# A change to a kernel

A Trainium2 kernel in Tile for eight cores. Each change is traced through the code before it is run; then its result is given, and at the end why.

## The inputs

From the reference program:

~~~python
kernel_name = 'mk_xattn_ffn_d1_seqx_r4_842b16'
~~~

The reference program's inputs, by name, type and shape, before any split over the cores:

~~~text
x: bfloat16 [8, 512, 256]
ctx_1024: bfloat16 [8, 512, 256]
L0_xattn_wq: bfloat16 [256, 256]
L0_xattn_bq: bfloat16 [256]
L0_xattn_wk: bfloat16 [256, 256]
L0_xattn_bk: bfloat16 [256]
L0_xattn_wv: bfloat16 [256, 256]
L0_xattn_bv: bfloat16 [256]
L0_xattn_wo: bfloat16 [256, 256]
L0_xattn_bo: bfloat16 [256]
L0_ffn_Wg: bfloat16 [256, 8]
L0_ffn_bg: bfloat16 [8]
L0_ffn_W1: bfloat16 [8, 256, 512]
L0_ffn_b1: bfloat16 [8, 512]
L0_ffn_W2: bfloat16 [8, 512, 256]
L0_ffn_b2: bfloat16 [8, 256]
~~~

## The kernel

This version passes the check below. Lines that stand in the diff are not repeated here, as marked.

~~~python
import ml_dtypes
import numpy as np
import concourse.bass as bass
import concourse.tile as tile
from concourse import mybir
BF = mybir.dt.bfloat16
F32 = mybir.dt.float32
# ... lines 8 to 122 stand in the diff
                for o in range(2):
                    nc.tensor.transpose(pt[:, kb, o * 128 : (o + 1) * 128], w_sb[k][:, o, kb * 128 : (kb + 1) * 128], ident)
            if k in "qk":
                o_ap, i_ap = dst[:, :, :, 0:16], pt[:].rearrange("p k (h d) -> p k h d", d=16)
            else:
                o_ap, i_ap = dst[:], pt[:]
            if eng is nc.scalar:
# ... lines 130 to 163 stand in the diff
                for kb in range(2):
                    nc.tensor.matmul(p_[:, ti, :], lhsT=ctxT[:, kb, t * 128 : (t + 1) * 128], rhs=wvT[:, kb, :], start=kb == 0, stop=kb == 1)
            nc.vector.tensor_tensor(
                out=vaug[:, 2 * t2 : 2 * t2 + 2, :, 0:16],
                in0=p_[:].rearrange("p t (h d) -> p t h d", d=16),
# ... lines 169 to 193 stand in the diff
            for qb in range(4):
                for g in range(4):
                    for j in range(4):
                        p_ = psM((128, T))
                        nc.tensor.matmul(
                            p_[:], lhsT=qT[32 * j : 32 * j + 32, g, qb * 128 : (qb + 1) * 128],
                            rhs=kT[32 * j : 32 * j + 32, g, :], start=True, stop=True,
                        )
                        nc.vector.tensor_reduce(out=mneg[:, qb, j, g : g + 1], in_=p_[:], axis=AX.X, op=ALU.max)
            nc.vector.tensor_scalar(out=mnb[:], in0=mneg[:], scalar1=-1.0, scalar2=None, op0=ALU.mult)
            for j in range(4):
                p_ = psM((4, T), BF)
                for qb in range(4):
                    nc.tensor.transpose(p_[:, qb * 128 : (qb + 1) * 128], mnb[:, qb, j, :], ident)
                mT = wk.tile([4, T], BF, name="mT")
# ... lines 209 to 346 stand in the diff
~~~

## The check

Each version is built for the chip and then run in the instruction-level simulator with its race detector on. The run must end, and the outputs must be finite and agree with the reference within bounds. A version can fail by a data race, a semaphore race, a deadlock, NaN or inf, wrong values, a read of memory that it has not written, or a refusal by the build. The simulator fills memory that was never written with NaN and refuses most reads of bytes that still belong to an earlier tile. Tile gives a tile its slot at its first write; tiles of one tag take their slots in the order in which the code first writes them, while other ready work may be reordered; a deadlock over slots is found when the kernel is built.

## Change 1, to the kernel above

~~~diff
--- before.py
+++ after.py
@@ -8,115 +8,114 @@
 ACT = mybir.ActivationFunctionType
 ALU = mybir.AluOpType
 AX = mybir.AxisListType
+ET = mybir.EngineType
 NH, DH, D, T, E, HID = 16, 16, 256, 512, 8, 512
-NCH = 2
-QC = T // NCH
-NQB = QC // 128
+NC = 4
 SAFE = 64.0
 def input_shard_spec():
     ax = ("core_a", "core_b", "hbm")
     return {"x": (ax, None, None), "ctx_1024": (ax, None, None)}
 def _consts():
-    c = np.zeros((128, 128 + 64), np.float32)
+    c = np.zeros((128, 128 + 128 + 128), np.float32)
     c[:, :128] = np.eye(128)
-    for g in range(4):
-        for j in range(4):
-            c[32 * j : 32 * j + 16, 128 + g * 16 + 4 * g + j] = 1.0
+    for j in range(4):
+        c[32 * j + 16, 128 + 32 * j : 128 + 32 * j + 32] = 1.0
+        for g in range(4):
+            c[32 * j : 32 * j + 16, 256 + 32 * g + j] = 1.0
     return c.astype(ml_dtypes.bfloat16)
 def kernel(tc: tile.TileContext, ins: dict, outs: list) -> None:
     nc = tc.nc
     out = outs[0]
     consts_d = nc.inline_tensor(_consts(), name="kconsts")
     nc.scalar.preload_act_table_set("natural_log_exp_and_others")
+    gd = [nc.dram_tensor(f"gdram{c}", [E, 128], BF) for c in range(NC)]
     with (
         tc.sbuf_pool(name="res", bufs=1) as res,
         tc.sbuf_pool(name="pt", bufs=6) as ptp,
         tc.sbuf_pool(name="wk", bufs=2) as wk,
         tc.psum_pool(name="ps", bufs=2) as ps,
+        tc.manual_schedule(engines={ET.PE, ET.Activation}),
     ):
         def psS(dt=F32, shape=(128, 2, 512)):
-            return ps.tile(list(shape), dt, tag="s", name="s")
+            return ps.tile(list(shape), dt, tag="s", name="s", bufs=3)
         def psM(shape, dt=F32):
-            return ps.tile(list(shape), dt, tag="m", name="m")
+            return ps.tile(list(shape), dt, tag="m", name="m", bufs=2)
         x_sb = res.tile([128, 4, D], BF, name="x_sb")
         ctx_sb = res.tile([128, 4, D], BF, name="ctx_sb")
         w_sb = {k: res.tile([128, 2, D], BF, name="w_" + k) for k in "qkvo"}
-        cst = res.tile([128, 192], BF, name="cst")
+        cst = res.tile([128, 384], BF, name="cst")
         b1r = res.tile([32, 128], BF, name="b1r")
         bqr = res.tile([4, 128], BF, name="bqr")
         bkr = res.tile([4, 128], BF, name="bkr")
         bv_bc = res.tile([128, D], BF, name="bv_bc")
-        bo_bc = res.tile([128, D], BF, name="bo_bc")
         bg_bc = res.tile([128, E], BF, name="bg_bc")
         wg_sb = res.tile([128, 2, E], BF, name="wg_sb")
-        b2_sb = res.tile([E, D], BF, name="b2_sb")
+        b2_sb = res.tile([128, D], BF, name="b2_sb")
         w1_sb = res.tile([128, 2 * E, HID], BF, name="w1_sb")
         w2_sb = res.tile([128, 4 * E, D], BF, name="w2_sb")
-        ident = cst[:, 0:128]
-        nc.sync.dma_start(out=ctx_sb[:], in_=ins["ctx_1024"][0].rearrange("(t p) d -> p t d", p=128))
-        nc.scalar.dma_start(out=x_sb[:], in_=ins["x"][0].rearrange("(t p) d -> p t d", p=128))
-        nc.gpsimd.dma_start(out=cst[:], in_=consts_d[:, :])
+        wqT = res.tile([128, 2, NH, 32], BF, name="wqT")
+        wkT = res.tile([128, 2, NH, 32], BF, name="wkT")
+        wvT = res.tile([128, 2, D], BF, name="wvT")
+        wop = res.tile([128, 2, NH, 32], BF, name="wop")
+        woT = res.tile([128, 4, D], BF, name="woT")
+        vaug = res.tile([128, 4, NH, 32], BF, name="vaug")
+        qT = res.tile([128, 4, T], BF, name="qT")
+        kT = res.tile([128, 4, T], BF, name="kT")
+        ident, sel, blk = cst[:, 0:128], cst[:, 128:256], cst[:, 256:384]
+        xv = ins["x"][0].rearrange("(t p) d -> p t d", p=128)
         def wload(eng, k):
             eng.dma_start(out=w_sb[k][:], in_=ins["L0_xattn_w" + k].rearrange("(o p) i -> p o i", p=128))
-        wload(nc.sync, "k")
-        wload(nc.scalar, "q")
-        wload(nc.sync, "v")
         nc.gpsimd.memset(bqr[:], 0.0)
         nc.gpsimd.memset(bkr[:], 0.0)
         nc.gpsimd.memset(bkr[:].rearrange("g (j d) -> g j d", d=32)[:, :, 16:17], 1.0)
+        nc.scalar.dma_start(out=x_sb[:, 0:1, :], in_=xv[:, 0:1, :])
+        nc.sync.dma_start(out=cst[:], in_=consts_d[:, :])
+        nc.sync.dma_start(out=ctx_sb[:], in_=ins["ctx_1024"][0].rearrange("(t p) d -> p t d", p=128))
+        wload(nc.scalar, "k")
+        wload(nc.sync, "q")
         nc.gpsimd.dma_start(out=bqr[:].rearrange("g (j d) -> g j d", d=32)[:, :, 0:16], in_=ins["L0_xattn_bq"].rearrange("(g j d) -> g j d", g=4, j=4))
         nc.gpsimd.dma_start(out=bkr[:].rearrange("g (j d) -> g j d", d=32)[:, :, 0:16], in_=ins["L0_xattn_bk"].rearrange("(g j d) -> g j d", g=4, j=4))
+        wload(nc.scalar, "v")
+        nc.sync.dma_start(out=x_sb[:, 1:4, :], in_=xv[:, 1:4, :])
+        nc.gpsimd.dma_start(out=bv_bc[:], in_=ins["L0_xattn_bv"][:].partition_broadcast(128))
         nc.sync.dma_start(out=b1r[:], in_=ins["L0_ffn_b1"].rearrange("e (h p) -> (e h) p", p=128))
-        nc.gpsimd.dma_start(out=bv_bc[:], in_=ins["L0_xattn_bv"][:].partition_broadcast(128))
         wload(nc.sync, "o")
-        nc.gpsimd.dma_start(out=bo_bc[:], in_=ins["L0_xattn_bo"][:].partition_broadcast(128))
         nc.gpsimd.dma_start(out=bg_bc[:], in_=ins["L0_ffn_bg"][:].partition_broadcast(128))
         nc.sync.dma_start(out=wg_sb[:], in_=ins["L0_ffn_Wg"].rearrange("(k p) e -> p k e", p=128))
-        nc.sync.dma_start(out=b2_sb[:], in_=ins["L0_ffn_b2"][:, :])
         w1v = ins["L0_ffn_W1"].rearrange("e (k p) h -> p (e k) h", p=128)
         w2v = ins["L0_ffn_W2"].rearrange("e (h p) d -> p (e h) d", p=128)
         for i in range(2):
             nc.sync.dma_start(out=w1_sb[:, 8 * i : 8 * i + 8, :], in_=w1v[:, 8 * i : 8 * i + 8, :])
+        for i in range(2):
             nc.sync.dma_start(out=w2_sb[:, 16 * i : 16 * i + 16, :], in_=w2v[:, 16 * i : 16 * i + 16, :])
-        wqT = res.tile([128, 2, NH, 32], BF, name="wqT")
-        wkT = res.tile([128, 2, NH, 32], BF, name="wkT")
-        wvT = res.tile([128, 2, D], BF, name="wvT")
-        woT = res.tile([128, 2, D], BF, name="woT")
-        vaug = res.tile([128, 4, NH, 17], BF, name="vaug")
-        nc.gpsimd.memset(wkT[:], 0.0)
+        cpw = res.tile([128, 8], F32, name="cpw")
+        cex = res.tile([128, 8], F32, name="cex")
+        iot = res.tile([128, E], F32, name="iot")
+        onec = res.tile([128, 1], BF, name="onec")
+        gTs = res.tile([128, NC, 128], BF, name="gTs")
+        gpad = res.tile([128, NC, 128], BF, name="gpad")
+        nc.vector.memset(wkT[:], 0.0)
+        nc.vector.memset(cpw[:], -0.5)
         nc.gpsimd.memset(wqT[:], 0.0)
-        nc.gpsimd.memset(vaug[:, :, :, 16:17], 1.0)
-        def layernorm(src, nb, tagp):
-            st = wk.tile([128, nb, 6], F32, name="st" + tagp)
-            mv = wk.tile([128, nb, 2], F32, name="mv" + tagp)
-            rs = wk.tile([128, nb], F32, name="rs" + tagp)
-            xn = wk.tile([128, nb, D], BF, name="xn" + tagp)
-            for b in range(nb):
-                nc.vector.bn_stats(out=st[:, b, :], in_=src[:, b, :])
-            for b in range(nb):
-                nc.vector.bn_aggr(out=mv[:, b, :], in_=st[:, b, :])
-            ve = wk.tile([128, nb], F32, name="ve" + tagp)
-            nc.vector.tensor_scalar(out=ve[:], in0=mv[:, :, 1], scalar1=1e-5, scalar2=None, op0=ALU.add)
-            nc.scalar.activation(out=rs[:], in_=ve[:], func=ACT.Ln)
-            nc.scalar.activation(out=rs[:], in_=rs[:], func=ACT.Exp, scale=-0.5)
-            for b in range(nb):
-                nc.vector.tensor_scalar(
-                    out=xn[:, b, :], in0=src[:, b, :], scalar1=mv[:, b, 0:1], scalar2=rs[:, b : b + 1],
-                    op0=ALU.subtract, op1=ALU.mult,
-                )
-            return xn
-        def transpose_tok(src, nb, eng, name, pool):
-            dst = pool.tile([128, 2, nb * 128], BF, name=name)
-            pt = psM((128, 2, nb * 128), BF)
-            for k in range(2):
-                for b in range(nb):
-                    nc.tensor.transpose(pt[:, k, b * 128 : (b + 1) * 128], src[:, b, k * 128 : (k + 1) * 128], ident)
-            if eng is nc.scalar:
-                nc.scalar.copy(out=dst[:], in_=pt[:])
-            else:
-                nc.vector.tensor_copy(out=dst[:], in_=pt[:])
-            return dst
-        ctxT = transpose_tok(ctx_sb, 4, nc.scalar, "ctxT", res)
+        nc.gpsimd.memset(vaug[:, :, :, 16:32], 1.0)
+        nc.gpsimd.memset(wop[:], 0.0)
+        nc.gpsimd.memset(cex[:], float(np.e))
+        nc.gpsimd.memset(b2_sb[:], 0.0)
+        nc.gpsimd.memset(gpad[:], 0.0)
+        nc.gpsimd.memset(onec[:], 1.0)
+        for e in range(E):
+            nc.gpsimd.memset(iot[:, e : e + 1], float(e))
+        nc.sync.dma_start(out=b2_sb[0:E, :], in_=ins["L0_ffn_b2"][:, :])
+        def ln_rows(src, dst, tg):
+            st = wk.tile([128, 6], F32, name="st" + tg)
+            mv = wk.tile([128, 2], F32, name="mv" + tg)
+            ve = wk.tile([128, 1], F32, name="ve" + tg)
+            rs = wk.tile([128, 1], F32, name="rs" + tg)
+            nc.vector.bn_stats(out=st[:], in_=src)
+            nc.vector.bn_aggr(out=mv[:], in_=st[:])
+            nc.vector.tensor_scalar(out=ve[:], in0=mv[:, 1:2], scalar1=1e-5, scalar2=None, op0=ALU.add)
+            nc.gpsimd.tensor_tensor(out=rs[:], in0=ve[:], in1=cpw[:, 0:1], op=ALU.pow)
+            nc.vector.tensor_scalar(out=dst, in0=src, scalar1=mv[:, 0:1], scalar2=rs[:, 0:1], op0=ALU.subtract, op1=ALU.mult)
         def wtrans(k, dst, eng):
             pt = psM((128, 2, D), BF)
             for kb in range(2):
@@ -130,34 +129,35 @@
                 nc.scalar.copy(out=o_ap, in_=i_ap)
             else:
                 nc.vector.tensor_copy(out=o_ap, in_=i_ap)
-        wtrans("k", wkT, nc.scalar)
-        xn = layernorm(x_sb, 4, "1")
-        wtrans("q", wqT, nc.scalar)
-        wtrans("v", wvT, nc.scalar)
-        bpt = psM((128, 40), BF)
-        nc.tensor.transpose(bpt[:, 0:32], b1r[:], ident[0:32, 0:32])
-        nc.tensor.transpose(bpt[:, 32:36], bqr[:], ident[0:4, 0:4])
-        nc.tensor.transpose(bpt[:, 36:40], bkr[:], ident[0:4, 0:4])
+        xn = res.tile([128, 4, D], BF, name="xn")
+        xnT = res.tile([128, 2, T], BF, name="xnT")
+        ctxT = res.tile([128, 2, T], BF, name="ctxT")
         bT = res.tile([128, 40], F32, name="bT")
-        nc.vector.tensor_copy(out=bT[:], in_=bpt[:])
-        xnT = transpose_tok(xn, 4, nc.vector, "xnT", res)
-        qT = res.tile([128, 4, T], BF, name="qT")
-        kT = res.tile([128, 4, T], BF, name="kT")
-        def qkproj(wT, src, dst, boff):
-            wv_ = wT[:].rearrange("p k h d -> p k (h d)")
-            for g2 in range(2):
-                p_ = psS()
-                for gi in range(2):
-                    g = 2 * g2 + gi
-                    for kb in range(2):
-                        nc.tensor.matmul(p_[:, gi, :], lhsT=wv_[:, kb, g * 128 : (g + 1) * 128], rhs=src[:, kb, :], start=kb == 0, stop=kb == 1)
-                    if gi == 0:
-                        nc.vector.tensor_scalar(out=dst[:, g, :], in0=p_[:, gi, :], scalar1=bT[:, boff + g : boff + g + 1], scalar2=None, op0=ALU.add)
-                    else:
-                        nc.scalar.activation(out=dst[:, g, :], in_=p_[:, gi, :], func=ACT.Identity, bias=bT[:, boff + g : boff + g + 1])
-        qkproj(wkT, ctxT, kT, 36)
-        qkproj(wqT, xnT, qT, 32)
-        for t2 in range(2):
+        wqv = wqT[:].rearrange("p k h d -> p k (h d)")
+        wkv = wkT[:].rearrange("p k h d -> p k (h d)")
+        def q_trans(c):
+            pt = psM((128, 2, 128), BF)
+            for k in range(2):
+                nc.tensor.transpose(pt[:, k, :], xn[:, c, k * 128 : (k + 1) * 128], ident)
+            nc.vector.tensor_copy(out=xnT[:, :, c * 128 : (c + 1) * 128], in_=pt[:])
+        def q_proj(c):
+            p_ = psM((128, 4, 128))
+            for g in range(4):
+                for kb in range(2):
+                    nc.tensor.matmul(p_[:, g, :], lhsT=wqv[:, kb, g * 128 : (g + 1) * 128], rhs=xnT[:, kb, c * 128 : (c + 1) * 128], start=kb == 0, stop=kb == 1)
+            nc.vector.tensor_tensor(
+                out=qT[:, :, c * 128 : (c + 1) * 128], in0=p_[:],
+                in1=bT[:, 32:36].rearrange("p (g o) -> p g o", o=1).to_broadcast([128, 4, 128]), op=ALU.add,
+            )
+        def k_proj(g, eng):
+            p_ = psM((128, T))
+            for kb in range(2):
+                nc.tensor.matmul(p_[:], lhsT=wkv[:, kb, g * 128 : (g + 1) * 128], rhs=ctxT[:, kb, :], start=kb == 0, stop=kb == 1)
+            if eng is nc.vector:
+                nc.vector.tensor_scalar(out=kT[:, g, :], in0=p_[:], scalar1=bT[:, 36 + g : 37 + g], scalar2=None, op0=ALU.add)
+            else:
+                nc.scalar.activation(out=kT[:, g, :], in_=p_[:], func=ACT.Identity, bias=bT[:, 36 + g : 37 + g])
+        def v_proj(t2):
             p_ = psM((128, 2, D))
             for ti in range(2):
                 t = 2 * t2 + ti
@@ -169,25 +169,207 @@
                 in1=bv_bc[:].rearrange("p (o h d) -> p o h d", o=1, d=16).to_broadcast([128, 2, NH, DH]),
                 op=ALU.add,
             )
-        wtrans("o", woT, nc.vector)
+        def bias_trans():
+            bpt = psM((128, 40), BF)
+            nc.tensor.transpose(bpt[:, 32:36], bqr[:], ident[0:4, 0:4])
+            nc.tensor.transpose(bpt[:, 36:40], bkr[:], ident[0:4, 0:4])
+            nc.tensor.transpose(bpt[:, 0:32], b1r[:], ident[0:32, 0:32])
+            nc.vector.tensor_copy(out=bT[:], in_=bpt[:])
+        def wo_prep():
+            for o in range(2):
+                pt = psM((128, 4, 128), BF)
+                for g in range(4):
+                    nc.tensor.transpose(pt[:, g, :], wop[:, o, 4 * g : 4 * g + 4, :].rearrange("p h d -> p (h d)"), ident)
+                nc.vector.tensor_copy(out=woT[:, :, o * 128 : (o + 1) * 128], in_=pt[:])
+            nc.sync.dma_start(out=woT[16:17, 0, :], in_=ins["L0_xattn_bo"].rearrange("(o d) -> o d", o=1))
+        def S(i):
+            c, g = divmod(i, 4)
+            ss = [psS(), psS()]
+            for kb in range(4):
+                for j in range(4):
+                    nc.tensor.matmul(
+                        ss[j // 2][:, j % 2, kb * 128 : (kb + 1) * 128],
+                        lhsT=kT[32 * j : 32 * j + 32, g, kb * 128 : (kb + 1) * 128],
+                        rhs=qT[32 * j : 32 * j + 32, g, c * 128 : (c + 1) * 128],
+                        start=True, stop=True,
+                    )
+            return ss
+        def EXP(s_):
+            pt = ptp.tile([128, 2, 4, 128], BF, name="pt")
+            nc.scalar.activation(out=pt[:].rearrange("p a b q -> p a (b q)"), in_=s_[:], func=ACT.Exp, scale=0.25)
+            return pt
+        U = [res.tile([128, 4, 128], BF, name=f"U{c}") for c in range(NC)]
+        def PV(i, pts):
+            c, g = divmod(i, 4)
+            pv = psM((128, 128))
+            for kb in range(4):
+                for j in range(4):
+                    nc.tensor.matmul(
+                        pv[32 * j : 32 * j + 32, :], lhsT=vaug[:, kb, 4 * g + j, :], rhs=pts[j // 2][:, j % 2, kb, :],
+                        start=kb == 0, stop=kb == 3,
+                    )
+            nc.vector.tensor_copy(out=U[c][:, g, :], in_=pv[:])
+        x1 = [res.tile([128, D], F32, name=f"x1_{c}") for c in range(NC)]
+        xn2T = [res.tile([128, 2, 128], BF, name=f"xn2T{c}") for c in range(NC)]
+        ha = [res.tile([128, E, 4, 128], BF, name=f"ha{c}") for c in range(NC)]
+        G = [res.tile([128, E, 128], BF, name=f"G{c}") for c in range(NC)]
+        attnT = [res.tile([128, 4, 128], BF, name=f"attnT{c}") for c in range(NC)]
+        xn2 = [res.tile([128, D], BF, name=f"xn2_{c}") for c in range(NC)]
+        def ch_sel(c):
+            z = psM((128, 512))
+            nc.tensor.matmul(z[:], lhsT=sel, rhs=U[c][:].rearrange("p g q -> p (g q)"), start=True, stop=True)
+            rz = wk.tile([128, 512], BF, name="rz")
+            with nc.allow_low_precision("softmax scale"):
+                nc.vector.reciprocal(out=rz[:], in_=z[:])
+            nc.vector.tensor_tensor(out=attnT[c][:].rearrange("p g q -> p (g q)"), in0=U[c][:].rearrange("p g q -> p (g q)"), in1=rz[:], op=ALU.mult)
+        def ch_out(c):
+            p_ = psM((128, D))
+            for g in range(4):
+                nc.tensor.matmul(p_[:], lhsT=attnT[c][:, g, :], rhs=woT[:, g, :], start=g == 0, stop=g == 3)
+            nc.vector.tensor_tensor(out=x1[c][:], in0=p_[:], in1=x_sb[:, c, :], op=ALU.add)
+            ln_rows(x1[c][:], xn2[c][:], "2")
+        def ch_tr(c):
+            pt = psM((128, 2, 128), BF)
+            for k in range(2):
+                nc.tensor.transpose(pt[:, k, :], xn2[c][:, k * 128 : (k + 1) * 128], ident)
+            nc.vector.tensor_copy(out=xn2T[c][:], in_=pt[:])
+        def ch_lg(c):
+            lg = psM((128, E))
+            for kb in range(2):
+                nc.tensor.matmul(lg[:], lhsT=xn2T[c][:, kb, :], rhs=wg_sb[:, kb, :], start=kb == 0, stop=kb == 1)
+            z = wk.tile([128, E], F32, name="z")
+            nc.vector.tensor_tensor(out=z[:], in0=lg[:], in1=bg_bc[:], op=ALU.add)
+            m8 = wk.tile([128, 8], F32, name="m8")
+            ix = wk.tile([128, 8], mybir.dt.uint32, name="ix")
+            nc.vector.max(out=m8[:], in_=z[:])
+            nc.vector.max_index(out=ix[:], in_max=m8[:], in_values=z[:])
+            P = nc.gpsimd
+            zs = wk.tile([128, E], F32, name="zs")
+            P.tensor_scalar(out=zs[:], in0=z[:], scalar1=m8[:, 0:1], scalar2=0.2, op0=ALU.subtract, op1=ALU.mult)
+            pr = wk.tile([128, E], F32, name="pr")
+            P.tensor_tensor(out=pr[:], in0=cex[:], in1=zs[:], op=ALU.pow)
+            ixf = wk.tile([128, 2], F32, name="ixf")
+            P.tensor_copy(out=ixf[:], in_=ix[:, 0:2])
+            mk = wk.tile([128, E], F32, name="mk")
+            mk2 = wk.tile([128, E], F32, name="mk2")
+            P.tensor_scalar(out=mk[:], in0=iot[:], scalar1=ixf[:, 0:1], scalar2=None, op0=ALU.is_equal)
+            P.tensor_scalar(out=mk2[:], in0=iot[:], scalar1=ixf[:, 1:2], scalar2=None, op0=ALU.is_equal)
+            P.tensor_tensor(out=mk[:], in0=mk[:], in1=mk2[:], op=ALU.add)
+            ssum = wk.tile([128, 1], F32, name="ssum")
+            nc.vector.tensor_reduce(out=ssum[:], in_=pr[:], axis=AX.X, op=ALU.add)
+            pm = wk.tile([128, E], F32, name="pm")
+            P.tensor_tensor(out=pm[:], in0=pr[:], in1=mk[:], op=ALU.mult)
+            den = wk.tile([128, 1], F32, name="den")
+            nc.vector.tensor_reduce(out=den[:], in_=pm[:], axis=AX.X, op=ALU.add)
+            nc.vector.scalar_tensor_tensor(out=den[:], in0=ssum[:], scalar=1e-9, in1=den[:], op0=ALU.mult, op1=ALU.add)
+            nc.vector.reciprocal(out=den[:], in_=den[:])
+            nc.vector.tensor_scalar(out=gpad[:, c, 0:E], in0=pm[:], scalar1=den[:, 0:1], scalar2=None, op0=ALU.mult)
+        def ch_gt(c):
+            gp = psM((128, 128), BF)
+            nc.tensor.transpose(gp[:], gpad[:, c, :], ident)
+            nc.vector.tensor_copy(out=gTs[:, c, :], in_=gp[:])
+            nc.sync.dma_start(out=gd[c][:, :], in_=gTs[0:E, c, :])
+            nc.sync.dma_start(out=G[c][:], in_=gd[c][:, :].partition_broadcast(128))
+        def w1_unit(c, e, pool):
+            hp = pool((128, 4, 128)) if pool is psM else psS()[:, 0, :].rearrange("p (h q) -> p h q", h=4)
+            for hb in range(4):
+                for kb in range(2):
+                    nc.tensor.matmul(hp[:, hb, :], lhsT=w1_sb[:, 2 * e + kb, hb * 128 : (hb + 1) * 128], rhs=xn2T[c][:, kb, :], start=kb == 0, stop=kb == 1)
+            nc.vector.tensor_tensor(
+                out=ha[c][:, e], in0=hp[:] if pool is psM else hp,
+                in1=bT[:, 4 * e : 4 * e + 4].rearrange("p (h o) -> p h o", o=1).to_broadcast([128, 4, 128]), op=ALU.add,
+            )
         sq = res.tile([128, 2, 4, T], BF, name="sq")
-        nc.gpsimd.tensor_tensor(out=sq[:, 0], in0=qT[:], in1=qT[:], op=ALU.mult)
-        nc.vector.tensor_tensor(out=sq[:, 1], in0=kT[:], in1=kT[:], op=ALU.mult)
-        n2 = psS()
-        for i in range(2):
+        def guard_sq():
+            nc.gpsimd.tensor_tensor(out=sq[:, 1], in0=kT[:], in1=kT[:], op=ALU.mult)
+            nc.gpsimd.tensor_tensor(out=sq[:, 0], in0=qT[:], in1=qT[:], op=ALU.mult)
+        mxt = res.tile([128, 2], F32, name="mxt")
+        def guard_n2(i):
+            n2 = psM((128, T))
             for g in range(4):
-                nc.tensor.matmul(n2[0:16, i, :], lhsT=cst[:, 128 + 16 * g : 144 + 16 * g], rhs=sq[:, i, g, :], start=g == 0, stop=g == 3)
-        mx = res.tile([16, 2], F32, name="mx")
-        nc.vector.tensor_reduce(out=mx[:], in_=n2[0:16], axis=AX.X, op=ALU.max)
-        fl = res.tile([16, 1], BF, name="fl")
-        nc.vector.tensor_scalar(out=fl[:], in0=mx[:, 0:1], scalar1=mx[:, 1:2], scalar2=float((4 * SAFE) ** 2), op0=ALU.mult, op1=ALU.is_gt)
-        ones = res.tile([16, 1], BF, name="ones")
-        nc.vector.memset(ones[:], 1.0)
-        fp = psM((1, 1))
-        nc.tensor.matmul(fp[:], lhsT=fl[:], rhs=ones[:], start=True, stop=True)
+                nc.tensor.matmul(n2[32 * g : 32 * g + 32, :], lhsT=blk[:, 32 * g : 32 * g + 32], rhs=sq[:, i, g, :], start=True, stop=True)
+            nc.vector.tensor_reduce(out=mxt[:, i : i + 1], in_=n2[:], axis=AX.X, op=ALU.max)
         fi = res.tile([1, 1], mybir.dt.int32, name="fi")
-        nc.vector.tensor_copy(out=fi[:], in_=fp[:])
-        flag = nc.values_load(fi[0:1, 0:1], min_val=0, max_val=16)
+        def guard_flag():
+            fl = res.tile([128, 1], BF, name="fl")
+            nc.vector.tensor_scalar(out=fl[:], in0=mxt[:, 0:1], scalar1=mxt[:, 1:2], scalar2=float((4 * SAFE) ** 2), op0=ALU.mult, op1=ALU.is_gt)
+            fp = psM((1, 1))
+            nc.tensor.matmul(fp[:], lhsT=fl[:], rhs=onec[:], start=True, stop=True)
+            nc.vector.tensor_copy(out=fi[:], in_=fp[:])
+        wtrans("k", wkT, nc.scalar)
+        for t2 in range(2):
+            pt = psS(BF, (128, 2, 256))
+            for k in range(2):
+                for b in range(2):
+                    nc.tensor.transpose(pt[:, k, b * 128 : (b + 1) * 128], ctx_sb[:, 2 * t2 + b, k * 128 : (k + 1) * 128], ident)
+            if t2 == 0:
+                nc.scalar.copy(out=ctxT[:, :, 0:256], in_=pt[:])
+            else:
+                nc.vector.tensor_copy(out=ctxT[:, :, 256:512], in_=pt[:])
+        ln_rows(x_sb[:, 0, :], xn[:, 0, :], "1")
+        wtrans("q", wqT, nc.scalar)
+        bias_trans()
+        q_trans(0)
+        k_proj(0, nc.scalar)
+        q_proj(0)
+        nxt = S(0)
+        wtrans("v", wvT, nc.vector)
+        k_proj(1, nc.vector)
+        for c in range(1, 4):
+            ln_rows(x_sb[:, c, :], xn[:, c, :], "1")
+        nc.gpsimd.tensor_copy(out=wop[:, :, :, 0:16], in_=w_sb["o"][:].rearrange("p o (h d) -> p o h d", d=16))
+        body = {}
+        def at(i, *fs):
+            body.setdefault(i, []).extend(fs)
+        at(0, lambda: v_proj(0), lambda: v_proj(1), lambda: k_proj(2, nc.vector))
+        at(1, lambda: k_proj(3, nc.vector), lambda: q_trans(1))
+        at(2, lambda: q_proj(1), lambda: q_trans(2))
+        at(3, lambda: q_proj(2), lambda: q_trans(3), lambda: q_proj(3))
+        at(4, lambda: wo_prep())
+        at(6, lambda: guard_n2(1))
+        at(9, lambda: guard_n2(0))
+        at(10, lambda: guard_flag())
+        spec = []
+        def att(i, *fs):
+            spec.append((i, fs))
+        for c in range(3):
+            b = 4 * c + 4
+            att(b, lambda c=c: ch_sel(c))
+            att(b + 1, lambda c=c: ch_out(c))
+            att(b + 3, lambda c=c: ch_tr(c), lambda c=c: ch_lg(c))
+            att(b + 5, lambda c=c: ch_gt(c))
+        w1s = {}
+        order = [(c, e) for c in range(4) for e in range(8)]
+        n_in = 0
+        for b in range(7, 16):
+            w1s[b] = order[n_in : n_in + 2]
+            n_in += 2
+        def attention(nxt, fillers):
+            prev = None
+            for i in range(16):
+                p0 = EXP(nxt[0])
+                n2 = S(i + 1) if i < 15 else None
+                p1 = EXP(nxt[1])
+                w = list(w1s.get(i, []))
+                if prev is not None:
+                    PV(i - 1, prev)
+                if fillers:
+                    for f in body.get(i, []):
+                        f()
+                if w and i % 4 == 0:
+                    w1_unit(*w.pop(0), psM)
+                for b, fs in spec:
+                    if b == i:
+                        for f in fs:
+                            f()
+                for ce in w:
+                    w1_unit(*ce, psM)
+                if i == 4 and fillers:
+                    guard_sq()
+                prev, nxt = (p0, p1), n2
+            PV(15, prev)
+        attention(nxt, True)
+        flag = nc.values_load(fi[0:1, 0:1], min_val=0, max_val=128)
         with tc.If(flag > 0):
             mneg = res.tile([128, 4, 4, 4], F32, name="mneg")
             mnb = res.tile([128, 4, 4, 4], BF, name="mnb")
@@ -209,138 +391,60 @@
                 nc.vector.tensor_copy(out=mT[:], in_=p_[:])
                 for g in range(4):
                     nc.sync.dma_start(out=qT[32 * j + 16 : 32 * j + 17, g, :], in_=mT[g : g + 1, :])
-        xb = res.tile([128, 4, D], F32, name="xb")
-        nc.gpsimd.tensor_tensor(out=xb[:], in0=x_sb[:], in1=bo_bc[:].rearrange("p (o d) -> p o d", o=1).to_broadcast([128, 4, D]), op=ALU.add)
-        x1s, xn2Ts, gates = [], [], []
-        for c in range(NCH):
-            attn = wk.tile([128, NQB, D], BF, name="attn")
-            for h8 in range(2):
-                pv = ps.tile([128, NQB, 8, 17], F32, tag="pv", name="pv")
-                for hp4 in range(4):
-                    hp = 4 * h8 + hp4
-                    g, j0 = hp // 2, 2 * (hp % 2)
-                    pts = []
-                    for u in range(2):
-                        s_ = psS()
-                        for kk in range(2):
-                            kb = 2 * u + kk
-                            for hi in range(2):
-                                r = 32 * (j0 + hi)
-                                nc.tensor.matmul(
-                                    s_[:, hi, kk * QC : (kk + 1) * QC],
-                                    lhsT=kT[r : r + 32, g, kb * 128 : (kb + 1) * 128],
-                                    rhs=qT[r : r + 32, g, c * QC : (c + 1) * QC],
-                                    start=True, stop=True,
-                                )
-                        pt = ptp.tile([128, 2, 2, QC], BF, name="pt")
-                        nc.scalar.activation(out=pt[:].rearrange("p a b q -> p a (b q)"), in_=s_[:], func=ACT.Exp, scale=0.25)
-                        pts.append(pt)
-                    for hi in range(2):
-                        hh = 2 * hp4 + hi
-                        for qb in range(NQB):
-                            for kb in range(4):
-                                nc.tensor.matmul(
-                                    pv[:, qb, hh, :],
-                                    lhsT=pts[kb // 2][:, hi, kb % 2, qb * 128 : (qb + 1) * 128],
-                                    rhs=vaug[:, kb, 8 * h8 + hh, :],
-                                    start=kb == 0, stop=kb == 3,
-                                )
-                rc = wk.tile([128, NQB, 8], F32, name="rc")
-                nc.vector.reciprocal(out=rc[:], in_=pv[:, :, :, 16])
-                nc.vector.tensor_tensor(
-                    out=attn[:].rearrange("p b (h d) -> p b h d", d=16)[:, :, 8 * h8 : 8 * h8 + 8, :],
-                    in0=pv[:, :, :, 0:16],
-                    in1=rc[:].rearrange("p b (h o) -> p b h o", o=1).to_broadcast([128, NQB, 8, 16]),
-                    op=ALU.mult,
+            attention(S(0), False)
+        rest = order[n_in:]
+        done = 0
+        rg = [list(range(8))]
+        every = [res.tile([128, 8, D], BF, name=f"every{c}") for c in range(NC)]
+        mine = [res.tile([128, D], BF, name=f"mine{c}") for c in range(NC)]
+        def gelu(c, e2):
+            hT = ptp.tile([128, 2, 4, 128], BF, name="hT")
+            nc.scalar.activation(out=hT[:].rearrange("p a b q -> p (a b q)"), in_=ha[c][:, 2 * e2 : 2 * e2 + 2].rearrange("p a b q -> p (a b q)"), func=ACT.Gelu)
+            hg = ptp.tile([128, 2, 4, 128], BF, name="hg")
+            for a in range(2):
+                eng = nc.gpsimd if (a == 1 and e2 % 4 != 3) else nc.vector
+                eng.tensor_tensor(
+                    out=hg[:, a], in0=hT[:, a],
+                    in1=G[c][:, 2 * e2 + a, :].rearrange("p (o q) -> p o q", o=1).to_broadcast([128, 4, 128]), op=ALU.mult,
                 )
-            attnT = transpose_tok(attn, NQB, nc.vector, "attnT", wk)
-            p_ = psM((128, NQB, D))
-            for qb in range(NQB):
-                for cb in range(2):
-                    nc.tensor.matmul(p_[:, qb, :], lhsT=attnT[:, cb, qb * 128 : (qb + 1) * 128], rhs=woT[:, cb, :], start=cb == 0, stop=cb == 1)
-            x1 = res.tile([128, NQB, D], F32, name=f"x1_{c}")
-            nc.vector.tensor_tensor(out=x1[:], in0=p_[:], in1=xb[:, c * NQB : (c + 1) * NQB, :], op=ALU.add)
-            xn2 = layernorm(x1, NQB, "2")
-            xn2T = transpose_tok(xn2, NQB, nc.vector, f"xn2T_{c}", res)
-            lg = psM((128, NQB, E))
-            for qb in range(NQB):
-                for kb in range(2):
-                    nc.tensor.matmul(lg[:, qb, :], lhsT=xn2T[:, kb, qb * 128 : (qb + 1) * 128], rhs=wg_sb[:, kb, :], start=kb == 0, stop=kb == 1)
-            z = wk.tile([128, NQB, E], F32, name="z")
-            nc.vector.tensor_tensor(out=z[:], in0=lg[:], in1=bg_bc[:].rearrange("p (o e) -> p o e", o=1).to_broadcast([128, NQB, E]), op=ALU.add)
-            m8 = wk.tile([128, NQB, 8], F32, name="m8")
-            ix = wk.tile([128, NQB, 8], mybir.dt.uint32, name="ix")
-            for qb in range(NQB):
-                nc.vector.max(out=m8[:, qb, :], in_=z[:, qb, :])
-                nc.vector.max_index(out=ix[:, qb, :], in_max=m8[:, qb, :], in_values=z[:, qb, :])
-            zs = wk.tile([128, NQB, E], F32, name="zs")
-            nc.vector.tensor_tensor(out=zs[:], in0=z[:], in1=m8[:, :, 0:1].to_broadcast([128, NQB, E]), op=ALU.subtract)
-            pr = wk.tile([128, NQB, E], F32, name="pr")
-            nc.scalar.activation(out=pr[:], in_=zs[:], func=ACT.Exp, scale=0.2)
-            ssum = wk.tile([128, NQB], F32, name="ssum")
-            nc.vector.tensor_reduce(out=ssum[:], in_=pr[:], axis=AX.X, op=ALU.add)
-            ixf = wk.tile([128, NQB, 2], F32, name="ixf")
-            nc.vector.tensor_copy(out=ixf[:], in_=ix[:, :, 0:2])
-            mk = wk.tile([128, NQB, E], F32, name="mk")
-            mk2 = wk.tile([128, NQB, E], F32, name="mk2")
-            if c == 0:
-                iot = res.tile([128, E], F32, name="iot")
-                for e in range(E):
-                    nc.gpsimd.memset(iot[:, e : e + 1], float(e))
-            iob = iot[:].rearrange("p (o e) -> p o e", o=1).to_broadcast([128, NQB, E])
-            nc.vector.tensor_tensor(out=mk[:], in0=iob, in1=ixf[:, :, 0:1].to_broadcast([128, NQB, E]), op=ALU.is_equal)
-            nc.vector.tensor_tensor(out=mk2[:], in0=iob, in1=ixf[:, :, 1:2].to_broadcast([128, NQB, E]), op=ALU.is_equal)
-            nc.vector.tensor_tensor(out=mk[:], in0=mk[:], in1=mk2[:], op=ALU.add)
-            nc.vector.tensor_tensor(out=pr[:], in0=pr[:], in1=mk[:], op=ALU.mult)
-            den = wk.tile([128, NQB], F32, name="den")
-            nc.vector.tensor_reduce(out=den[:], in_=pr[:], axis=AX.X, op=ALU.add)
-            nc.vector.scalar_tensor_tensor(out=den[:], in0=ssum[:], scalar=1e-9, in1=den[:], op0=ALU.mult, op1=ALU.add)
-            nc.vector.reciprocal(out=den[:], in_=den[:])
-            gt = res.tile([128, NQB, E], F32, name=f"gt_{c}")
-            nc.vector.tensor_tensor(out=gt[:], in0=pr[:], in1=den[:].rearrange("p (b o) -> p b o", o=1).to_broadcast([128, NQB, E]), op=ALU.mult)
-            gb = wk.tile([128, NQB, E], BF, name="gb")
-            nc.vector.tensor_copy(out=gb[:], in_=gt[:])
-            gp = psM((E, NQB * 128), BF)
-            for qb in range(NQB):
-                nc.tensor.transpose(gp[:, qb * 128 : (qb + 1) * 128], gb[:, qb, :], ident)
-            gT = wk.tile([E, NQB * 128], BF, name="gT")
-            nc.vector.tensor_copy(out=gT[:], in_=gp[:])
-            b2p = psM((128, NQB, D))
-            for qb in range(NQB):
-                nc.tensor.matmul(b2p[:, qb, :], lhsT=gT[:, qb * 128 : (qb + 1) * 128], rhs=b2_sb[:], start=True, stop=True)
-            nc.vector.tensor_tensor(out=x1[:], in0=b2p[:], in1=x1[:], op=ALU.add)
-            x1s.append(x1)
-            xn2Ts.append(xn2T)
-            gates.append(gt)
-        rg = [list(range(8))]
-        for c in range(NCH):
-            x1, xn2T, gt = x1s[c], xn2Ts[c], gates[c]
-            mine = res.tile([128, NQB, D], BF, name=f"mine{c}")
-            for e in range(E):
-                hps = ps.tile([128, 4, QC], F32, tag="s", name="s")
+            return hg
+        ys = {}
+        def w2(c, e2, hg):
+            if e2 == 0:
+                ys[c] = psS()[:, 0, 0:D]
+                nc.tensor.matmul(ys[c], lhsT=gTs[:, c, :], rhs=b2_sb[:], start=True, stop=False)
+            for a in range(2):
                 for hb in range(4):
-                    for kb in range(2):
-                        nc.tensor.matmul(hps[:, hb, :], lhsT=w1_sb[:, 2 * e + kb, hb * 128 : (hb + 1) * 128], rhs=xn2T[:, kb, :], start=kb == 0, stop=kb == 1)
-                ha = wk.tile([128, 4, QC], BF, name="ha")
-                nc.vector.tensor_tensor(
-                    out=ha[:], in0=hps[:], in1=bT[:, 4 * e : 4 * e + 4].rearrange("p (h o) -> p h o", o=1).to_broadcast([128, 4, QC]), op=ALU.add
-                )
-                hT = wk.tile([128, 4, QC], BF, name="hT")
-                nc.scalar.activation(out=hT[:], in_=ha[:], func=ACT.Gelu)
-                yp = psM((128, NQB, D))
-                for qb in range(NQB):
-                    for hb in range(4):
-                        nc.tensor.matmul(yp[:, qb, :], lhsT=hT[:, hb, qb * 128 : (qb + 1) * 128], rhs=w2_sb[:, 4 * e + hb, :], start=hb == 0, stop=hb == 3)
-                dst = mine if e == E - 1 else x1
-                for qb in range(NQB):
-                    nc.vector.scalar_tensor_tensor(out=dst[:, qb, :], in0=yp[:, qb, :], scalar=gt[:, qb, e : e + 1], in1=x1[:, qb, :], op0=ALU.mult, op1=ALU.add)
-            every = res.tile([128, 8, NQB * D], BF, name=f"every{c}")
-            with tc.collective(replica_groups=rg, shared_outs=[every[:]], sems=1) as cc:
+                    nc.tensor.matmul(ys[c], lhsT=hg[:, a, hb, :], rhs=w2_sb[:, 4 * (2 * e2 + a) + hb, :], start=False, stop=(e2 == 3 and a == 1 and hb == 3))
+        def fin(c):
+            nc.vector.tensor_tensor(out=mine[c][:], in0=ys[c], in1=x1[c][:], op=ALU.add)
+            with tc.collective(replica_groups=rg, shared_outs=[every[c][:]], sems=1) as cc:
                 (recv,) = cc.sems
-                inc = cc.remote_dma_broadcast_einops(every[:], mine[:].rearrange("p b d -> p (b d)"), remote_sem=recv, repeat="R p f -> S p R f")
-                cc.wait_inc(recv, inc, acquire=[every[:]])
-            ov = out.rearrange("r (c b p) d -> c b p r d", c=NCH, b=NQB)
-            ev = every[:].rearrange("p r (b d) -> p r b d", d=D)
-            for b in range(NQB):
-                eng = nc.sync if b % 2 == 0 else nc.scalar
-                eng.dma_start(out=ov[c, b], in_=ev[:, :, b, :])
+                inc = cc.remote_dma_broadcast_einops(every[c][:], mine[c][:], remote_sem=recv, repeat="R p f -> S p R f")
+                cc.wait_inc(recv, inc, acquire=[every[c][:]])
+            nc.sync.dma_start(out=out[:, c * 128 : (c + 1) * 128, :].rearrange("r p d -> p r d"), in_=every[c][:])
+        hgs = {(c, e2): gelu(c, e2) for c in range(2) for e2 in range(0)}
+        rest2 = [x for x in rest if x[0] == 2]
+        rest3 = [x for x in rest if x[0] == 3]
+        w1_unit(*rest2[0], psM)
+        ch_sel(3)
+        for ce in rest2[1:2]:
+            w1_unit(*ce, psM)
+        ch_out(3)
+        for ce in rest2[2:6]:
+            w1_unit(*ce, psM)
+        ch_tr(3)
+        ch_lg(3)
+        seq = [(c, e2) for c in range(NC) for e2 in range(4)]
+        r3 = list(rest3)
+        for n, (c, e2) in enumerate(seq):
+            hg = gelu(c, e2)
+            w2(c, e2, hg)
+            if n == 2:
+                ch_gt(2)
+            if n >= 1 and r3:
+                w1_unit(*r3.pop(0), psM)
+            if n == 4:
+                ch_gt(3)
+            if e2 == 3:
+                fin(c)
~~~

### Trace

1. Hunks in order.
   - Constants: `cst` grows from 192 to 384 columns, split into `ident`, `sel`, `blk`. The `NC` chunks are 128 queries wide.
   - Setup: `gd` DRAM buffers appear, along with `manual_schedule` for PE and Activation. Tag "s" gets `bufs=3`, tag "m" gets `bufs=2`, and tag "pv" goes away.
   - Residents: padded `wop`, `woT`, `vaug`, plus `gpad`, `gTs`, `cpw`, `cex`. The loads are reordered.
   - `ln_rows` uses `pow` on GpSimd in place of Ln/Exp.
   - Projections move into functions.
   - Attention becomes S, EXP, PV, with chain functions as fillers. The guard is read after one whole attention, and the `tc.If` body repeats attention.
   - The tail is GELU, a gate multiply, one accumulation per chunk, and four collectives in place of two.

2. PSUM space. A `psS` tile of (128,2,512) F32 is 4 KiB, or 2 banks; three make 6 banks. The largest "m" tiles, (128,4,128) F32 and (128,512) F32, are one bank; two make 2. The total is 8 of 8, and it fits.

3. SBUF bytes per partition.
   - Inputs and weights up to `w2_sb`: about 43.6k.
   - `wqT` through `vaug`: 13.3k. `qT` and `kT`: 8.2k.
   - `gTs`, `gpad`, `xn`, `xnT`, `ctxT`: 8.2k.
   - `U`, `x1`, `xn2T`: 10.2k. `ha`: 32.8k. `G`: 8.2k. `attnT` and `xn2`: 6.1k.
   - `sq`: 8.2k. `every`: 16.4k. `mine`: 2k.
   - This gives about 158k. The pool `ptp` holds three tags of 6 × 2048 = 36.9k, and `wk` about 5.5k.
   - The total is near 200k against about 208 KiB usable, a margin above 10 KiB.

4. Do the s slots deadlock with PE in code order? `S(0)` holds slots 0 and 1. At i=0, `EXP(nxt[0])` precedes `S(1)`, which writes slot 2 and then slot 0. Slot 0 waits only for that exp, which is earlier on Activation and depends on `S(0)` alone. `EXP(nxt[1])` does not need `S(1)`. At i=15, `n2` is None. No cycle forms. The "pt" tag has 6 slots and 4 live tiles.

5. Does any filler need data produced later?
   - `S(1)` at i=0 reads `kT` g=1, from `k_proj(1)` before the loop. `S(2)` at i=1 reads g=2, from `at(0)`. `S(3)` at i=2 reads g=3, from `at(1)`.
   - `S(4)`, issued at i=3 ahead of the fillers, reads chunk 1, from `q_proj(1)` in `at(2)`. Chunks 2 and 3 come at i=3, before `S(8)` and `S(12)`.
   - `PV(0)` at i=1 follows both `v_proj` calls.
   - `ch_sel(0)` at i=4 follows `PV(3)` in the same trip. `ch_out(0)` at 5 follows `wo_prep` at 4.
   - `guard_sq` at the end of i=4 follows every `q_proj`. `guard_n2` comes at 6 and 9, the flag at 10.

6. W1 units. `w1s[7]` is (0,0),(0,1), run after the spec of trip 7, which contains `ch_tr(0)`. Trips 8 and 12 pop one unit ahead of the spec: (0,2) and (1,2), whose transposes came at 7 and 11. Trip 15 takes (2,0),(2,1) after `ch_tr(2)`. Nine trips use 18 units. `rest2` has six, run as 1+1+4. `rest3` has eight, popped at n=1 to 8, before n=12 first reads `ha[3]`. Every unit is produced once, in time.

7. Gates. The spec for c=2 at b+5=17 never runs, so is `ch_gt(2)` missing? It is called at n==2, before chunk 2 starts at n=8. `ch_gt(3)` at n==4 precedes n=12. Chunks 0 and 1 run at 9 and 13.

8. Row and column tiling in PSUM. In S, row tile j writes `ss[j // 2][:, j % 2, ...]`, one bank per j, so within one call of `S` no two row tiles share a bank. In PV the four accumulations are interleaved, but output j occupies partitions 32j to 32j+31. The Trainium skill's PSUM page makes groups in different quadrants of one bank independent. `guard_n2` likewise uses one quadrant per g. In `q_proj` and `w1_unit` each group ends before the next `start`.

9. The long accumulation `ys[c]` opens with the b2 matmul at `start=True`, and all later ones carry `start=False`. Other PE writes meanwhile go to "m" tiles, and the next chunk's ys takes another s slot. Its bank is not cleared.

10. Values of the new algebra.
    - `vaug[..., 16:32]` is one, so U rows 32j+16 hold Z. `sel` has ones at row 32j+16 over columns 32j to 32j+31, spreading Z over the head's rows.
    - After the reciprocal and multiply, row 16 of g=0 is about 1, and `woT[16:17, 0, :]` is `bo`. That replaces the old `xb` addition. The remaining padding rows of `woT` come from zeroed `wop`, so they add nothing.
    - `woT` rows 32j+d match head 4g+j on both sides.
    - `blk` gives row 32g+j the norm of head 4g+j for q and k alike, so the products pair correctly.

11. Unwritten bytes? `b2_sb` is zeroed and rows 0 to 7 loaded. `gpad` is zeroed and columns 0 to 7 written, so `gTs` rows 8 up are zero, with no NaN times zero in the K=128 matmul. `x_sb` is loaded in 0:1 and 1:4. `wqT`, `wkT`, `wop` are zeroed. PV writes all 128 partitions of `pv`. `bkr` and `bqr` are zeroed ahead of the strided loads.

12. Engine legality. GpSimd reads only SBUF, such as `ve`, `z`, `ix`, `hT`, `qT`. No VectorE instruction takes two PSUM tensors. The bf16 reciprocal stands under `allow_low_precision`. Queue DMAs keep dtype, as `gTs` and `gd` are both BF. Whether `pow` on GpSimd is accepted, the Trainium skill does not say.

13. The DRAM bounce: `out=gd[c][:, :], in_=gTs[0:E, c, :]`, then `out=G[c][:], in_=gd[c][:, :].partition_broadcast(128)`, both on sync. The Trainium skill's DMA page says one queue does not order a read after an earlier write; a completion wait is needed. Neither DMA carries an explicit wait, so the order rests on the dependencies generated between accesses of the same tensor. `gd` comes from `nc.dram_tensor`, not from a pool. Conflicts of named tensors are normally recorded, but no printed line settles it. This stays the open risk.

14. The If body rewrites `U`, `x1`, `ha` and `G` by the same functions after `qT` row 16 is replaced; it omits the projections, whose outputs persist. Names that the If body writes and that are read after it were first written before it, so skipping it leaves valid data.

15. Collectives: each chunk has its own `mine[c]`, `every[c]` and `recv`, with the wait acquiring `every[c]` before the output DMA. Rows c*128+p match the "(t p)" load.

16. No certain fault was found. The riskiest access is the `gd` read-back, ordered only by generated dependencies; the riskiest on-chip access is interleaved PV, closed by `pv[32 * j : 32 * j + 32, :]`. More bf16 rounding in Z and the gates is modest. The forecast is a pass, with a race on `gd` next.

Verdict before the run: it passes the check (chance of passing: 71 in 100).

### Result

The version passed the check.

## Why change 1 passed

A near version read memory that it had not written, or went out of bounds:

~~~text
concourse.bass_interp.WorkerFailure: Worker process crashed during simulation: 1 (exit code 1), 2 (exit code 1), 3 (exit code 1), 4 (exit code 1), 5 (exit code 1), 6 (exit code 1), 7 (exit code 1), 8 (exit code 1)
Worker 1 raised RuntimeError: Attempt to read data for sbuf tensor xn2T0_190 (id: 48) accessed memory that's uninitialized
(The other workers' errors are in this exception's `raised`, and on stderr.)
~~~

From that version to this one:

~~~diff
--- before.py
+++ after.py
@@ -357,11 +357,11 @@
                     for f in body.get(i, []):
                         f()
-                if w:
-                    w1_unit(*w[0], psM)
+                if w and i % 4 == 0:
+                    w1_unit(*w.pop(0), psM)
                 for b, fs in spec:
                     if b == i:
                         for f in fs:
                             f()
-                for ce in w[1:]:
+                for ce in w:
                     w1_unit(*ce, psM)
                 if i == 4 and fillers:
~~~

The easiest place to break is the code order between `ch_tr(c)`, which writes `xn2T[c]`, and the first `w1_unit(c, ...)`, which reads it. PE is under `manual_schedule`, and a read traced before the write finds no earlier writer to wait for.

`w1s[7]` is (0,0),(0,1), and `att(b + 3, ...)` puts `ch_tr(0)` in trip 7, `ch_tr(1)` in 11, `ch_tr(2)` in 15. The near version ran `w1_unit(*w[0], psM)` ahead of the spec loop on every trip that had units, 7 to 15. On trip 7 that is unit (0,0), reading `xn2T[0]` before anything has written it; the message names `xn2T0_190` as uninitialized.

Here `if w and i % 4 == 0:` lets a unit go first only on trips 8 and 12: (0,2) and (1,2), whose transposes came on trips 7 and 11. Trip 11 runs (1,0),(1,1) after `ch_tr(1)`, and trip 15 runs (2,0),(2,1) after `ch_tr(2)`, through `for ce in w:`. `w` is a copy made by `list(w1s.get(i, []))`, so the pop leaves `w1s` whole for the second `attention` in the If body.

The rule, a read must follow its write in the traced order, comes from the message and the code.

On a chip. No chip run of this version is shown, and a pass in the simulator leaves that open.

The trace in hindsight. The forecast was right, and step 6 decided it: it recounted trips 7, 8, 12 and 15 against `ch_tr`; trip 11 closes the same way.

Step 6's "`rest3` has eight, popped at n=1 to 8, before n=12" holds: `order[18:]` is six units of chunk 2 and eight of chunk 3. Step 2's 8 banks and step 7's placement of `ch_gt(2)` also hold.

Step 13 rested on a guess about recorded accesses to `gd`; the pass settles it for the simulator only. Step 12's open question on `pow` closes for the build and simulator. Step 16 names `gd` and PV as riskiest, while the near run shows the `xn2T` order was the fragile one.

To carry over. When fillers are interleaved by trip number in a hand-scheduled loop, list for each trip which unit runs before and after the producer placed in that same trip, the trips where a new chunk starts above all.
